# A change to a kernel

A Trainium2 kernel in raw Bass. Each change is traced through the code before it is run; then its result is given, and at the end why.

## The inputs

From the reference program:

~~~python
kernel_name = 'mk_perceiver_d1_seqx_r8_c9bd00'
~~~

The reference program's inputs, by name, type and shape:

~~~text
x: float32 [16, 32, 512]
ctx_4096: float32 [16, 512, 512]
L0_xattn_Wq: float32 [512, 512]
L0_xattn_Wk: float32 [512, 128]
L0_xattn_Wv: float32 [512, 128]
L0_xattn_Wo: float32 [512, 512]
L0_attn_Wq: float32 [512, 512]
L0_attn_Wk: float32 [512, 128]
L0_attn_Wv: float32 [512, 128]
L0_attn_Wo: float32 [512, 512]
L0_ffn_weight_q3: int8 [8192, 12]
L0_ffn_weight_norm: float32 [8192, 1]
L0_ffn_bias: float32 [512]
~~~

## The kernel

This version passes the check below. Parts that the changes do not touch are left out, as marked.

~~~python
from contextlib import ExitStack
import numpy as np
import concourse.bass as bass
from concourse import mybir
from concourse.alu_op_type import AluOpType as ALU
F32 = mybir.dt.float32
F32R = mybir.dt.float32r
BF16 = mybir.dt.bfloat16
I32 = mybir.dt.int32
U8 = mybir.dt.uint8
ACT = mybir.ActivationFunctionType
AX = mybir.AxisListType.X
P = 128
B, S, D, KEYS = 16, 32, 512, 512
HEADS, G, HD = 32, 8, 16
R = HEADS // G
KV = G * HD
C = D // P
KT = KEYS // P
TOK = B * S
TILES = TOK // P
BPT = P // S
GS = 32
SCALE = float(HD) ** -0.5
EPS = 1e-5
MASKED = -1e30
NGRP = D * TILES // GS
NTRIP = NGRP * GS // 8
K_PART = (0, 0, 0, 1, 1, 2)
Q_PART = (0, 1, 2, 0, 1, 0)
SLOTS = len(K_PART)
STACK = SLOTS * HD
HALF = G // 2
MROWS = 3 * HALF
ROWS = STACK + MROWS
VW = HD + 1
def constants():
    inv = (1.0 / np.float32(10000.0) ** (np.arange(0, HD, 2, dtype=np.float32)[: HD // 2] / np.float32(HD))).astype(np.float32)
    ang = np.arange(S, dtype=np.float32)[:, None] * inv[None, :]
    cos, sin = np.cos(ang).astype(np.float32), np.sin(ang).astype(np.float32)
    rope = np.stack([np.concatenate([cos, cos], 1), np.concatenate([-sin, sin], 1)], 1)
    rope = np.tile(rope, (P // S, 1, 1)).astype(np.float32)
# ... lines 43 to 52 left out
def perceiver(nc, x_d, ctx_d, xwq_d, xwk_d, xwv_d, xwo_d, swq_d, swk_d, swv_d, swo_d, q3_d, norm_d, bias_d,
              rope_d, causal_d, group_mask_d, batch_mask_d, sel_d, ident_d, out_d):
    kscr = nc.dram_tensor("kscr", [2, SLOTS, KV, KEYS], BF16).ap()
    qscr = nc.dram_tensor("qscr", [B, SLOTS, KV, P], BF16).ap()
    xf = x_d.rearrange("b s d -> (b s) d").rearrange("(t p) d -> p t d", p=P)
    of = out_d.rearrange("b s d -> (b s) d").rearrange("(t p) d -> t p d", p=P)
    with ExitStack() as ctx:
        def sb(name, shape, dt=F32):
            return ctx.enter_context(nc.sbuf_tensor(name, shape, dt))
        def sem(name):
            return ctx.enter_context(nc.semaphore(name))
        ident = sb("ident_sb", [P, P])
# ... lines 65 to 71 left out
        wkv_h = sb("wkv_h", [P, 2, C, KV], F32R)
        wkv_l = sb("wkv_l", [P, 2, C, KV], F32R)
        wo = sb("wo", [P, R, D])
        swq = sb("swq", [P, C, D])
        wT = sb("wT", [P, C, D])
        cx = sb("cx", [P, 2, KT, D])
        cT_h = sb("cT_h", [P, C, KEYS], F32R)
        cT_l = sb("cT_l", [P, C, KEYS], F32R)
        kparts = sb("kparts", [P, 2, 3, KEYS], BF16)
        kres = sb("kres", [P, 2, KEYS])
        vT = sb("vT", [P, KEYS])
        vaug = sb("vaug", [P, 4, KT, G, VW])
# ... lines 84 to 86 left out
        negmax = sb("negmax", [P, 2, G])
        maxres = sb("maxres", [P, 2, HALF])
        mparts = sb("mparts", [P, 2, 3, HALF], BF16)
        pT = sb("pT", [P, 4, KT, P])
        rden = sb("rden", [P, 2, G])
        o_sb = sb("o_sb", [P, 2, G, HD])
        oT = sb("oT", [P, TILES, R, P])
        xs = sb("xs", [P, TILES, D])
        st = sb("st", [P, TILES, 6])
# ... lines 96 to 99 left out
        region = sb("region", [P, 11264])
        def carve(sizes):
            at, parts = 0, []
            for size in sizes:
                parts.append(region[:, at:at + size])
                at += size
            assert at <= 11264
            return parts
        xwq, xhT, xh, qparts, wnat = carve((2048, 2048, 2048, 3072, 2048))
        xwq = xwq.rearrange("p (c n) -> p c n", c=C)
        xhT = xhT.rearrange("p (c n) -> p c n", c=C)
        xh = xh.rearrange("p (t n) -> p t n", t=TILES)
        qparts = qparts.bitcast(BF16).rearrange("p (k b r t) -> p k b r t", k=3, b=B, r=R)
        swkv, swo, x1, xn, xnT, rot_a, rot_b, q2T, kbd, sm, vbd, o2, o2T, p2 = carve(
            (1024, 2048, 512, 512, 512, 640, 640, 512, 1024, 512, 512, 512, 512, 1024))
        swkv = swkv.rearrange("p (c n) -> p c n", c=C)
        swo = swo.rearrange("p (r n) -> p r n", r=R)
        xnT = xnT.rearrange("p (c n) -> p c n", c=C)
        q2T = q2T.rearrange("p (b n) -> p b n", b=BPT)
        kbd = kbd.rearrange("p (b g k) -> p b g k", b=BPT, g=G)
        sm = sm.rearrange("p (b g k) -> p b g k", b=2, g=G)
        vbd = vbd.rearrange("p (g b d) -> p g b d", g=G, b=BPT)
        o2 = o2.rearrange("p (b g d) -> p b g d", b=BPT, g=G)
        o2T = o2T.rearrange("p (r b t) -> p r b t", r=R, b=BPT)
        p2 = p2.rearrange("p (g b k) -> p g b k", g=G, b=BPT)
# ... lines 125 to 134 left out
        def bank(name):
            return ctx.enter_context(nc.psum_tensor(name, [P, 512], F32))
        b_t = bank("b_t")
        b_x = bank("b_x")
        b_kv = bank("b_kv")
        b_s = bank("b_s")
        b_c = [bank(f"b_c{i}") for i in range(2)]
        b_d = bank("b_d")
        b_y = bank("b_y")
        names = """wkv_loaded consts_loaded ident_loaded x_loaded xwq_loaded sel_loaded packed_loaded
            wkv_high wkv_split identh_ready ones_ready ctx_transposed ctx_high ctx_low k_summed v_chunk k_high k_res
            k_mid k_low vT_ready v_transposed v_ready s_ready max_ready mpart_high mpart_res mpart_mid mpart_ready
            m_transposed mrows_ready st_ready exp_ready pv_ready rden_ready o_ready o_transposed oT_ready
            ln1_step ln1_var ln1_std xh_ready xh_transposed xhT_ready q_summed q_high q_res q_mid q_low
            wq_ordered zeros_ready unpack_step unpacked w_scaled w_step w_ready w_transposed wT_ready weights_loaded tail_weights_loaded
            wo_summed x1_ready ln_stats ln_aggr ln_var ln_std ln_rstd xn_ready xn_transposed xnT_ready
# ... lines 151 to 155 left out
        (wkv_loaded, consts_loaded, ident_loaded, x_loaded, xwq_loaded, sel_loaded, packed_loaded,
         wkv_high, wkv_split, identh_ready, ones_ready, ctx_transposed, ctx_high, ctx_low, k_summed, v_chunk, k_high, k_res,
         k_mid, k_low, vT_ready, v_transposed, v_ready, s_ready, max_ready, mpart_high, mpart_res, mpart_mid, mpart_ready,
         m_transposed, mrows_ready, st_ready, exp_ready, pv_ready, rden_ready, o_ready, o_transposed, oT_ready,
         ln1_step, ln1_var, ln1_std, xh_ready, xh_transposed, xhT_ready, q_summed, q_high, q_res, q_mid, q_low,
         wq_ordered, zeros_ready, unpack_step, unpacked, w_scaled, w_step, w_ready, w_transposed, wT_ready, weights_loaded, tail_weights_loaded,
         wo_summed, x1_ready, ln_stats, ln_aggr, ln_var, ln_std, ln_rstd, xn_ready, xn_transposed, xnT_ready,
# ... lines 163 to 167 left out
        k_stored = [sem(f"k_stored{i}") for i in range(2)]
# ... lines 169 to 171 left out
        FIRST, LAST, TRIPS = -2, B + 1, 3
# ... lines 173 to 182 left out
        def looped(trip):
            return not isinstance(trip, int)
        def live(m, trip):
            return looped(trip) or 0 <= m < B
        def wait(eng, semaphore, per, m, extra, trip):
            base = per * m + extra
            if looped(trip):
                assert base >= 0
                eng.wait_ge(semaphore, 4 * per * trip + base)
            elif base > 0:
                eng.wait_ge(semaphore, base)
        def wait_ring(eng, semaphores, m, trip, dmas=1):
            ring = len(semaphores)
            base = 16 * dmas * (m // ring + 1)
            if looped(trip):
                eng.wait_ge(semaphores[m % ring], 16 * dmas * (4 // ring) * trip + base)
            elif m >= 0:
                eng.wait_ge(semaphores[m % ring], base)
        def count(eng, semaphore, value):
            if value > 0:
                eng.wait_ge(semaphore, value)
        block = ctx.enter_context(nc.Block())
        @block.sync
        def _(sp):
# ... lines 207 to 216 left out
            def slot(n, trip):
                m = n + 1
                if looped(trip):
                    through, transposed, split, stored = (
                        sp.snap(step * trip + base) for step, base in
                        ((4 * G, G * (n - 1) + 1), (4 * C, C * m + C), (4, m + 1), (32 * SLOTS, 16 * SLOTS * (m // 2 + 1))))
                else:
                    through, transposed, split, stored = G * (n - 1) + 1, C * m + C, m + 1, 16 * SLOTS * (m // 2 + 1)
                if live(m, trip):
                    if looped(trip) or n >= 1:
                        sp.wait_ge(st_ready, through)
                    sp.wait_ge(k_high, split)
                    sp.wait_ge(k_low, split)
                    for s, part in enumerate(K_PART):
                        sp.dma_start(kscr[m % 2, s], kparts[:, m % 2, part]).then_inc(k_stored[m % 2], 16)
                if live(n + 3, trip):
                    if looped(trip) or m >= 0:
                        sp.wait_ge(ctx_transposed, transposed)
                    load_ctx(n + 3, trip)
                if live(m, trip):
                    sp.wait_ge(k_stored[m % 2], stored)
                    if not looped(trip) and m == 0:
                        sp.wait_ge(q_summed, R)
                    if not looped(trip) and m in (2, 3):
                        sp.wait_ge(unpacked, 1)
                    sp.dma_start(kstack[0:STACK, m % 4],
                                 kscr[m % 2].rearrange("s (d g) n -> (s d) g n", g=G)).then_inc(kstack_loaded[m % 4], 16)
                    if looped(trip) or m > 0:
                        load_qstack(m, trip)
            def between(n):
                if n == -1:
                    sp.wait_ge(q_high, R)
                    sp.wait_ge(q_low, R)
                    for t in range(TILES):
                        bs = slice(BPT * t, BPT * t + BPT)
                        for s, part in enumerate(Q_PART):
                            sp.dma_start(qscr[bs, s].rearrange("b p n -> p b n"),
                                         qparts[:, part, bs].rearrange("p b r t -> p b (r t)")).then_inc(q_stored[t], 16)
                        if t == 0:
                            sp.wait_ge(q_stored[0], 16 * SLOTS)
                            load_qstack(0, 0)
                if n == 0:
                    for t in range(1, TILES):
                        sp.wait_ge(q_stored[t], 16 * SLOTS)
                    sp.wait_ge(w_transposed, C)
                    sp.dma_start(swkv[:, :, 0:KV], swk_d.rearrange("(c p) n -> p c n", p=P)).then_inc(tail_weights_loaded, 16)
                    sp.dma_start(swkv[:, :, KV:2 * KV], swv_d.rearrange("(c p) n -> p c n", p=P)).then_inc(tail_weights_loaded, 16)
                    for g in range(G):
                        sp.dma_start(swo[HD * g:HD * g + HD],
                                     swo_d[R * HD * g:R * HD * (g + 1)].rearrange("(r d) n -> d r n", r=R)).then_inc(tail_weights_loaded, 16)
            slots(sp, slot, 1, between)
            for t in range(TILES):
                sp.wait_ge(out_ready, t + 1)
                sp.dma_start(of[t], xn).then_inc(out_stored, 16)
            sp.wait_ge(out_stored, 16 * TILES)
        @block.gpsimd
        def _(pool):
# ... lines 274 to 280 left out
            def key_parts(m, trip):
                wait(pool, k_res, 1, m, 1, trip)
                wait_ring(pool, k_stored, m - 2, trip, SLOTS)
                nc.gpsimd.tensor_tensor(kparts[:, m % 2, 1], kres[:, m % 2], zeros[:], ALU.add).then_inc(k_mid, 1)
                wait(pool, k_mid, 1, m, 1, trip)
                nc.gpsimd.tensor_tensor(kparts[:, m % 2, 2], kres[:, m % 2], kparts[:, m % 2, 1], ALU.subtract).then_inc(k_low, 1)
            def max_parts(m, half, trip):
                nm = negmax[:, m % 2, HALF * half:HALF * half + HALF]
                wait(pool, max_ready, G, m, HALF * (half + 1), trip)
                wait(pool, m_transposed, 2, m - 1, half + 1, trip)
                nc.gpsimd.tensor_tensor(mparts[:, half, 0], nm, zeros[:, 0:HALF], ALU.add).then_inc(mpart_high, 1)
                wait(pool, mpart_high, 2, m, half + 1, trip)
                nc.gpsimd.tensor_tensor(maxres[:, half], nm, mparts[:, half, 0], ALU.subtract).then_inc(mpart_res, 1)
                wait(pool, mpart_res, 2, m, half + 1, trip)
                nc.gpsimd.tensor_tensor(mparts[:, half, 1], maxres[:, half], zeros[:, 0:HALF], ALU.add).then_inc(mpart_mid, 1)
                wait(pool, mpart_mid, 2, m, half + 1, trip)
                nc.gpsimd.tensor_tensor(mparts[:, half, 2], maxres[:, half], mparts[:, half, 1], ALU.subtract).then_inc(mpart_ready, 1)
            def slot(n, trip):
                if live(n - 1, trip):
                    max_parts(n - 1, 1, trip)
                if live(n, trip):
                    max_parts(n, 0, trip)
                if live(n + 2, trip):
                    key_parts(n + 2, trip)
            def between(n):
                if n == -2:
                    for r in range(R):
                        res = xh[:, r].rearrange("p (b t) -> p b t", t=S)
                        pool.wait_ge(q_res, r + 1)
                        nc.gpsimd.tensor_copy(qparts[:, 1, :, r], res).then_inc(q_mid, 1)
                        pool.wait_ge(q_mid, r + 1)
                        nc.gpsimd.tensor_tensor(qparts[:, 2, :, r], res, qparts[:, 1, :, r], ALU.subtract).then_inc(q_low, 1)
                if n == -1:
                    wide = wnat.rearrange("p (n k) -> p n k", k=GS)
                    pool.wait_ge(packed_loaded, 32)
                    nc.gpsimd.tensor_scalar(wnorm[:, 1], wnorm[:, 0], 2.0, None, ALU.mult).then_inc(w_scaled, 1)
                    pool.wait_ge(w_scaled, 1)
                    pool.wait_ge(unpacked, 1)
                    nc.gpsimd.tensor_tensor(wide, wide, wnorm[:, 1].unsqueeze(2).to_broadcast([P, NGRP, GS]), ALU.mult).then_inc(w_step, 1)
                    pool.wait_ge(w_step, 1)
                    nc.gpsimd.tensor_tensor(wide, wide, wnorm[:, 0].unsqueeze(2).to_broadcast([P, NGRP, GS]), ALU.subtract).then_inc(w_ready, 1)
# ... lines 322 to 336 left out
        def _(act):
# ... lines 338 to 346 left out
            nc.scalar.activation(wkv_h[:, 0].rearrange("p c (d g) -> p c d g", g=G),
                                 wkv_raw[:, 0].rearrange("p c (g d) -> p c d g", g=G), ACT.Copy).then_inc(wkv_high, 1)
            nc.scalar.activation(wkv_h[:, 1], wkv_raw[:, 1], ACT.Copy).then_inc(wkv_high, 1)
            act.wait_ge(ident_loaded, 16)
            nc.scalar.activation(ident_h[:], ident[:], ACT.Copy).then_inc(identh_ready, 1)
            def max_rows(m, half, trip):
                wait(act, m_transposed, 2, m, half + 1, trip)
                nc.scalar.activation(qstack[STACK:ROWS, m % 4, HALF * half:HALF * half + HALF],
                                     b_x[STACK:ROWS, 0:P // 2].bitcast(BF16).unsqueeze(1).to_broadcast([MROWS, HALF, P]),
                                     ACT.Copy).then_inc(mrows_ready, 1)
            def slot(n, trip):
                for g in range(G):
                    if g < C and live(n + 2, trip):
                        m = n + 2
                        wait(act, ctx_transposed, C, m, g + 1, trip)
                        wait(act, v_chunk, C, m - 1, g + 1, trip)
                        nc.scalar.activation(cT_h[:, g], b_t[:], ACT.Copy).then_inc(ctx_high, 1)
                    if g == 0 and live(n + 1, trip):
                        m = n + 1
                        wait(act, v_chunk, C, m, C, trip)
                        wait(act, v_transposed, 1, m, 0, trip)
                        nc.scalar.activation(vT[:], b_kv[:], ACT.Copy).then_inc(vT_ready, 1)
                    if live(n - 1, trip):
                        m = n - 1
                        wait(act, st_ready, G, m, g + 1, trip)
                        wait(act, pv_ready, G, m, g - 3, trip)
                        nc.scalar.activation(pT[:, g % 4], b_c[g % 2][:].rearrange("p (a n) -> p a n", a=KT),
                                             ACT.Exp, scale=SCALE).then_inc(exp_ready, 1)
                    if g == 1 and live(n - 1, trip):
                        max_rows(n - 1, 1, trip)
                    if g == 5 and live(n + 2, trip):
                        m = n + 2
                        wait(act, k_summed, 1, m, 1, trip)
                        wait_ring(act, k_stored, m - 2, trip, SLOTS)
                        nc.scalar.activation(kparts[:, m % 2, 0], b_kv[:], ACT.Copy).then_inc(k_high, 1)
                    if g == 6 and live(n, trip):
                        max_rows(n, 0, trip)
                    if not looped(trip) and n == 0 and g >= 4:
                        act.wait_ge(w_transposed, g - 3)
                        nc.scalar.activation(wT[:, g - 4], b_y[:], ACT.Copy).then_inc(wT_ready, 1)
            def between(n):
                if n == -2:
                    act.wait_ge(ln1_var, 1)
                    nc.scalar.activation(rstd[:], mv[:, :, 1], ACT.Sqrt).then_inc(ln1_std, 1)
                    for t in range(TILES):
                        act.wait_ge(xh_transposed, t + 1)
                        nc.scalar.activation(xhT[:, :, P * t:P * t + P], (b_x, b_y)[t % 2][:].rearrange("p (c n) -> p c n", c=C),
                                             ACT.Copy).then_inc(xhT_ready, 1)
                    for r in range(R):
                        act.wait_ge(q_summed, r + 1)
                        nc.scalar.activation(qparts[:, 0, :, r], b_c[r % 2][:].rearrange("p (b t) -> p b t", t=S),
                                             ACT.Copy).then_inc(q_high, 1)
                    for g in range(G):
                        act.dma_start(wo[HD * g:HD * g + HD],
                                      xwo_d[R * HD * g:R * HD * (g + 1)].rearrange("(r d) n -> d r n", r=R)).then_inc(weights_loaded, 16)
                    act.dma_start(swq[:], swq_d.rearrange("(c p) n -> p c n", p=P)).then_inc(weights_loaded, 16)
                    act.wait_ge(unpacked, 1)
                    for i in (0, 2, 3):
                        act.dma_start(kstack[STACK:ROWS, i].bitcast(I32), sel_d).then_inc(sel_loaded, 16)
# ... lines 406 to 431 left out
        def _(dve):
            dve.wait_ge(wkv_high, 2)
            nc.vector.tensor_tensor(wkv_l[:, 0].rearrange("p c (d g) -> p c d g", g=G),
                                    wkv_raw[:, 0].rearrange("p c (g d) -> p c d g", g=G),
                                    wkv_h[:, 0].rearrange("p c (d g) -> p c d g", g=G).bitcast(F32), ALU.subtract).then_inc(wkv_split, 1)
            nc.vector.tensor_tensor(wkv_l[:, 1], wkv_raw[:, 1], wkv_h[:, 1].bitcast(F32), ALU.subtract).then_inc(wkv_split, 1)
            def normalise(m, trip):
                acc = b_d[:, 0:G * VW].rearrange("p (g v) -> p g v", v=VW)
                wait(dve, pv_ready, G, m, G, trip)
                nc.vector.reciprocal(rden[:, m % 2], acc[:, :, HD]).then_inc(rden_ready, 1)
                wait(dve, rden_ready, 1, m, 1, trip)
                nc.vector.tensor_tensor(o_sb[:, m % 2], acc[:, :, 0:HD],
                                        rden[:, m % 2].unsqueeze(2).to_broadcast([P, G, HD]), ALU.mult).then_inc(o_ready, 1)
            def slot(n, trip):
                for g in range(G):
                    if g < C and live(n + 2, trip):
                        m = n + 2
                        wait(dve, ctx_high, C, m, g + 1, trip)
                        nc.vector.tensor_tensor(cT_l[:, g], b_t[:], cT_h[:, g].bitcast(F32), ALU.subtract).then_inc(ctx_low, 1)
                    if live(n, trip):
                        wait(dve, s_ready, G, n, g + 1, trip)
                        if g % HALF == 0:
                            wait(dve, mpart_res, 2, n - 2, g // HALF + 1, trip)
                        nc.vector.tensor_reduce(negmax[:, n % 2, g:g + 1], b_s[:], AX, ALU.max, negate=True).then_inc(max_ready, 1)
                    if g == 1 and live(n - 2, trip):
                        normalise(n - 2, trip)
                    if g == 3 and live(n - 2, trip):
                        m = n - 2
                        wait(dve, o_transposed, 1, m, 1, trip)
                        tile = m // BPT + trip
                        nc.vector.tensor_copy(oT[:, tile, :, S * (m % BPT):S * (m % BPT) + S],
                                              b_x[:, 0:P].rearrange("p (r t) -> p r t", r=R)).then_inc(oT_ready, 1)
                    if g == 4 and live(n + 1, trip):
                        m = n + 1
                        wait(dve, v_transposed, 1, m, 1, trip)
                        nc.vector.tensor_copy(vaug[:, m % 4, :, :, 0:HD],
                                              b_x[:].rearrange("p (a g d) -> p a g d", a=KT, g=G)).then_inc(v_ready, 1)
                    if g == 5 and live(n + 2, trip):
                        m = n + 2
                        wait(dve, k_high, 1, m, 1, trip)
                        wait(dve, k_low, 1, m - 2, 1, trip)
                        nc.vector.tensor_tensor(kres[:, m % 2], b_kv[:], kparts[:, m % 2, 0], ALU.subtract).then_inc(k_res, 1)
            def between(n):
                if n == -2:
                    dve.wait_ge(x_loaded, 16)
# ... lines 477 to 494 left out
                    SHR, SHL, AND, OR = ALU.logical_shift_right, ALU.logical_shift_left, ALU.bitwise_and, ALU.bitwise_or
# ... lines 496 to 583 left out
        def _(pe):
            def ctx_chunk(m, c, trip):
                if c == 0:
                    wait_ring(pe, ctx_loaded, m, trip)
                wait(pe, ctx_low, C, m, c, trip)
                for a in range(KT):
                    last = nc.tensor.transpose(b_t[:, P * a:P * a + P], cx[:, m % 2, a, P * c:P * c + P], ident[:])
                last.then_inc(ctx_transposed, 1)
            def project(m, which, c, trip):
                wait(pe, ctx_low, C, m, c + 1, trip)
                if c == 0:
                    if which == 0:
                        wait(pe, vT_ready, 1, m, 0, trip)
                    else:
                        wait(pe, k_res, 1, m, 1, trip)
                nc.tensor.matmul(b_kv[:], wkv_h[:, which, c], cT_h[:, c], start=(c == 0), stop=False)
                nc.tensor.matmul(b_kv[:], wkv_l[:, which, c], cT_h[:, c], start=False, stop=False)
                last = nc.tensor.matmul(b_kv[:], wkv_h[:, which, c], cT_l[:, c], start=False, stop=(c == C - 1))
                if which == 1:
                    last.then_inc(v_chunk, 1)
                elif c == C - 1:
                    last.then_inc(k_summed, 1)
            def max_rows(m, half, trip):
                wait(pe, mpart_ready, 2, m, half + 1, trip)
                nc.tensor.transpose(b_x[STACK:ROWS, 0:P // 2].bitcast(BF16),
                                    mparts[:, half].rearrange("p k j -> p (k j)"), ident_h[:]).then_inc(m_transposed, 1)
            def times_v(m, g, trip):
                wait(pe, exp_ready, G, m, g + 1, trip)
                if g == 0:
                    wait(pe, v_ready, 1, m, 1, trip)
                    wait(pe, o_ready, 1, m, 0, trip)
                for a in range(KT):
                    last = nc.tensor.matmul(b_d[:, VW * g:VW * g + VW], pT[:, g % 4, a], vaug[:, m % 4, a, g],
                                            start=(a == 0), stop=(a == KT - 1))
                last.then_inc(pv_ready, 1)
            def slot(n, trip):
                for g in range(G):
                    if g == 0 and live(n + 1, trip):
                        project(n + 1, 1, C - 1, trip)
                    if live(n, trip):
                        if g == 0:
                            wait_ring(pe, kstack_loaded, n, trip)
                            wait_ring(pe, qstack_loaded, n, trip)
                        wait(pe, max_ready, G, n, g, trip)
                        nc.tensor.matmul(b_s[:], qstack[0:STACK, n % 4, g], kstack[0:STACK, n % 4, g],
                                         start=True, stop=True).then_inc(s_ready, 1)
                    if g < C and live(n + 2, trip):
                        ctx_chunk(n + 2, g, trip)
                    if live(n - 1, trip):
                        m = n - 1
                        wait(pe, exp_ready, G, m, g - 1, trip)
                        if g % HALF == 0:
                            wait(pe, mrows_ready, 2, m, g // HALF + 1, trip)
                        for a in range(KT):
                            last = nc.tensor.matmul(b_c[g % 2][:, P * a:P * a + P], kstack[0:ROWS, m % 4, g, P * a:P * a + P],
                                                    qstack[0:ROWS, m % 4, g], start=True, stop=True)
                        last.then_inc(st_ready, 1)
                    m, behind = (n - 1, g - 1) if g else (n - 2, G - 1)
                    if live(m, trip):
                        times_v(m, behind, trip)
                    if g == 1 and live(n - 1, trip):
                        wait(pe, mrows_ready, 2, n - 1, 1, trip)
                        max_rows(n - 1, 1, trip)
                    if g == 3 and live(n - 2, trip):
                        m = n - 2
                        wait(pe, o_ready, 1, m, 1, trip)
                        if live(n - 1, trip):
                            wait(pe, mrows_ready, 2, n - 1, 2, trip)
                        nc.tensor.transpose(b_x[:, 0:P], o_sb[:, m % 2].rearrange("p g d -> p (g d)"), ident[:]).then_inc(o_transposed, 1)
                    if g == 4 and live(n + 1, trip):
                        m = n + 1
                        wait(pe, vT_ready, 1, m, 1, trip)
                        wait(pe, v_ready, 1, m, 0, trip)
                        if live(n - 1, trip):
                            wait(pe, mrows_ready, 2, n - 1, 2, trip)
                        if live(n - 2, trip):
                            wait(pe, oT_ready, 1, n - 2, 1, trip)
                        for a in range(KT):
                            last = nc.tensor.transpose(b_x[:, P * a:P * a + P], vT[:, P * a:P * a + P], ident[:])
                        last.then_inc(v_transposed, 1)
                    if g == 6 and live(n, trip):
                        if live(n + 1, trip):
                            wait(pe, v_ready, 1, n + 1, 1, trip)
                        elif live(n - 2, trip):
                            wait(pe, oT_ready, 1, n - 2, 1, trip)
                        if not looped(trip) and n == 0:
                            pe.wait_ge(identh_ready, 1)
                            pe.wait_ge(sel_loaded, 64)
                        max_rows(n, 0, trip)
                    if not looped(trip) and n == 0 and g >= 4:
                        pe.wait_ge(w_ready, 1)
                        count(pe, wT_ready, g - 4)
                        for t in range(TILES):
                            at = D * t + P * (g - 4)
                            last = nc.tensor.transpose(b_y[:, P * t:P * t + P], wnat[:, at:at + P], ident[:])
                        last.then_inc(w_transposed, 1)
                    if g >= 1 and live(n + 2, trip):
                        if not looped(trip) and n == -2 and g == 1:
                            pe.wait_ge(wkv_split, 2)
                        project(n + 2, (g - 1) // C, (g - 1) % C, trip)
            def between(n):
                if n == -2:
                    for t in range(TILES):
                        pe.wait_ge(xh_ready, t + 1)
                        count(pe, xhT_ready, t - 1)
                        for c in range(C):
                            last = nc.tensor.transpose((b_x, b_y)[t % 2][:, P * c:P * c + P], xh[:, t, P * c:P * c + P], ident[:])
                        last.then_inc(xh_transposed, 1)
                    pe.wait_ge(xhT_ready, TILES)
                    pe.wait_ge(wq_ordered, C)
                    for r in range(R):
                        count(pe, q_res, r - 1)
                        for c in range(C):
                            last = nc.tensor.matmul(b_c[r % 2][:], wq_dg[:, c, r], xhT[:, c], start=(c == 0), stop=(c == C - 1))
                        last.then_inc(q_summed, 1)
                    pe.wait_ge(q_res, R)
# ... lines 700 to 758 left out
_INS = ["x", "ctx_4096", "L0_xattn_Wq", "L0_xattn_Wk", "L0_xattn_Wv", "L0_xattn_Wo", "L0_attn_Wq", "L0_attn_Wk",
        "L0_attn_Wv", "L0_attn_Wo", "L0_ffn_weight_q3", "L0_ffn_weight_norm", "L0_ffn_bias"]
def kernel(**inputs):
# ... lines 762 to 771 left out
    for name, a in arrays.items():
        feeds[f"in_{name}_dram"] = a
        args.append(nc.dram_tensor(f"in_{name}_dram", a.shape, _mybir.dt.from_np(a.dtype), kind="ExternalInput").ap())
    out = nc.dram_tensor("out_dram", (B, S, D), F32, kind="ExternalOutput").ap()
# ... lines 776 to 779 left out
~~~

## The check

Each version is built for the chip and then run in the instruction-level simulator with its race detector on. The run must end, and the outputs must be finite and agree with the reference within bounds. A version can fail by a data race, a semaphore race, a deadlock, NaN or inf, wrong values, a read of memory that it has not written, or a refusal by the build. The simulator fills memory that was never written with NaN and refuses most reads of bytes that still belong to an earlier tile. The race detector takes semaphore waits and drains, with what follows from them, as order. Queue order serves between TensorE's matmuls and transposes, except in the row-tile case below; on another engine it does not order a compute instruction's write after an earlier compute instruction's read, whatever the distance. It also counts as data races, when nothing orders them, two engines on one PSUM bank and 32-partition quadrant, reads included; two matmuls from different row tiles of one tiling mode into one bank and quadrant; and two Pool instructions in which different Q7 cores both read or both write the same 16 partitions, the cores being counted from each operand's start partition. A wait on an engine's compute instruction covers its earlier compute instructions. Most reads of SBUF or PSUM bytes last written under another tensor's name are refused, padding included.

## Change 1, to the kernel above

~~~diff
--- before.py
+++ after.py
@@ -33,7 +33,7 @@
 HALF = G // 2
 MROWS = 3 * HALF
 ROWS = STACK + MROWS
-VW = HD + 1
+VW = 2 * HD
 def constants():
     inv = (1.0 / np.float32(10000.0) ** (np.arange(0, HD, 2, dtype=np.float32)[: HD // 2] / np.float32(HD))).astype(np.float32)
     ang = np.arange(S, dtype=np.float32)[:, None] * inv[None, :]
@@ -87,8 +87,8 @@
         negmax = sb("negmax", [P, 2, G])
         maxres = sb("maxres", [P, 2, HALF])
         mparts = sb("mparts", [P, 2, 3, HALF], BF16)
-        pT = sb("pT", [P, 4, KT, P])
         rden = sb("rden", [P, 2, G])
+        o_raw = sb("o_raw", [P, 2, P])
         o_sb = sb("o_sb", [P, 2, G, HD])
         oT = sb("oT", [P, TILES, R, P])
         xs = sb("xs", [P, TILES, D])
@@ -106,12 +106,13 @@
             assert at <= 11264
             return parts
         xwq, xhT, xh, qparts, wnat = carve((2048, 2048, 2048, 3072, 2048))
+        pT = region[:, 0:G * KT * P].rearrange("p (g a n) -> p g a n", g=G, a=KT)
         xwq = xwq.rearrange("p (c n) -> p c n", c=C)
         xhT = xhT.rearrange("p (c n) -> p c n", c=C)
         xh = xh.rearrange("p (t n) -> p t n", t=TILES)
         qparts = qparts.bitcast(BF16).rearrange("p (k b r t) -> p k b r t", k=3, b=B, r=R)
-        swkv, swo, x1, xn, xnT, rot_a, rot_b, q2T, kbd, sm, vbd, o2, o2T, p2 = carve(
-            (1024, 2048, 512, 512, 512, 640, 640, 512, 1024, 512, 512, 512, 512, 1024))
+        x1, xn, xnT, rot_a, rot_b, kbd, _, swkv, swo, q2T, sm, vbd, o2, o2T, p2 = carve(
+            (512, 512, 512, 640, 640, 1024, 256, 1024, 2048, 512, 512, 512, 512, 512, 1024))
         swkv = swkv.rearrange("p (c n) -> p c n", c=C)
         swo = swo.rearrange("p (r n) -> p r n", r=R)
         xnT = xnT.rearrange("p (c n) -> p c n", c=C)
@@ -136,15 +137,17 @@
             return ctx.enter_context(nc.psum_tensor(name, [P, 512], F32))
         b_t = bank("b_t")
         b_x = bank("b_x")
-        b_kv = bank("b_kv")
+        b_k = bank("b_k")
+        b_v = bank("b_v")
         b_s = bank("b_s")
         b_c = [bank(f"b_c{i}") for i in range(2)]
         b_d = bank("b_d")
-        b_y = bank("b_y")
+        b_y = b_t
+        MCOL = 2 * P
         names = """wkv_loaded consts_loaded ident_loaded x_loaded xwq_loaded sel_loaded packed_loaded
             wkv_high wkv_split identh_ready ones_ready ctx_transposed ctx_high ctx_low k_summed v_chunk k_high k_res
             k_mid k_low vT_ready v_transposed v_ready s_ready max_ready mpart_high mpart_res mpart_mid mpart_ready
-            m_transposed mrows_ready st_ready exp_ready pv_ready rden_ready o_ready o_transposed oT_ready
+            m_transposed mrows_ready st_ready exp_ready pv_ready oraw_ready oraw_transposed rden_ready o_ready o_transposed oT_ready
             ln1_step ln1_var ln1_std xh_ready xh_transposed xhT_ready q_summed q_high q_res q_mid q_low
             wq_ordered zeros_ready unpack_step unpacked w_scaled w_step w_ready w_transposed wT_ready weights_loaded tail_weights_loaded
             wo_summed x1_ready ln_stats ln_aggr ln_var ln_std ln_rstd xn_ready xn_transposed xnT_ready
@@ -156,7 +159,7 @@
         (wkv_loaded, consts_loaded, ident_loaded, x_loaded, xwq_loaded, sel_loaded, packed_loaded,
          wkv_high, wkv_split, identh_ready, ones_ready, ctx_transposed, ctx_high, ctx_low, k_summed, v_chunk, k_high, k_res,
          k_mid, k_low, vT_ready, v_transposed, v_ready, s_ready, max_ready, mpart_high, mpart_res, mpart_mid, mpart_ready,
-         m_transposed, mrows_ready, st_ready, exp_ready, pv_ready, rden_ready, o_ready, o_transposed, oT_ready,
+         m_transposed, mrows_ready, st_ready, exp_ready, pv_ready, oraw_ready, oraw_transposed, rden_ready, o_ready, o_transposed, oT_ready,
          ln1_step, ln1_var, ln1_std, xh_ready, xh_transposed, xhT_ready, q_summed, q_high, q_res, q_mid, q_low,
          wq_ordered, zeros_ready, unpack_step, unpacked, w_scaled, w_step, w_ready, w_transposed, wT_ready, weights_loaded, tail_weights_loaded,
          wo_summed, x1_ready, ln_stats, ln_aggr, ln_var, ln_std, ln_rstd, xn_ready, xn_transposed, xnT_ready,
@@ -258,7 +261,6 @@
                 if n == 0:
                     for t in range(1, TILES):
                         sp.wait_ge(q_stored[t], 16 * SLOTS)
-                    sp.wait_ge(w_transposed, C)
                     sp.dma_start(swkv[:, :, 0:KV], swk_d.rearrange("(c p) n -> p c n", p=P)).then_inc(tail_weights_loaded, 16)
                     sp.dma_start(swkv[:, :, KV:2 * KV], swv_d.rearrange("(c p) n -> p c n", p=P)).then_inc(tail_weights_loaded, 16)
                     for g in range(G):
@@ -298,10 +300,10 @@
             def slot(n, trip):
                 if live(n - 1, trip):
                     max_parts(n - 1, 1, trip)
+                if live(n + 1, trip):
+                    key_parts(n + 1, trip)
                 if live(n, trip):
                     max_parts(n, 0, trip)
-                if live(n + 2, trip):
-                    key_parts(n + 2, trip)
             def between(n):
                 if n == -2:
                     for r in range(R):
@@ -352,45 +354,50 @@
             def max_rows(m, half, trip):
                 wait(act, m_transposed, 2, m, half + 1, trip)
                 nc.scalar.activation(qstack[STACK:ROWS, m % 4, HALF * half:HALF * half + HALF],
-                                     b_x[STACK:ROWS, 0:P // 2].bitcast(BF16).unsqueeze(1).to_broadcast([MROWS, HALF, P]),
+                                     b_x[STACK:ROWS, MCOL:MCOL + P // 2].bitcast(BF16).unsqueeze(1).to_broadcast([MROWS, HALF, P]),
                                      ACT.Copy).then_inc(mrows_ready, 1)
             def slot(n, trip):
                 for g in range(G):
-                    if g < C and live(n + 2, trip):
-                        m = n + 2
-                        wait(act, ctx_transposed, C, m, g + 1, trip)
-                        wait(act, v_chunk, C, m - 1, g + 1, trip)
-                        nc.scalar.activation(cT_h[:, g], b_t[:], ACT.Copy).then_inc(ctx_high, 1)
                     if g == 0 and live(n + 1, trip):
+                        m = n + 1
+                        wait(act, k_summed, 1, m, 1, trip)
+                        wait_ring(act, k_stored, m - 2, trip, SLOTS)
+                        nc.scalar.activation(kparts[:, m % 2, 0], b_k[:], ACT.Copy).then_inc(k_high, 1)
+                    if g == 1 and live(n + 1, trip):
                         m = n + 1
                         wait(act, v_chunk, C, m, C, trip)
                         wait(act, v_transposed, 1, m, 0, trip)
-                        nc.scalar.activation(vT[:], b_kv[:], ACT.Copy).then_inc(vT_ready, 1)
+                        nc.scalar.activation(vT[:], b_v[:], ACT.Copy).then_inc(vT_ready, 1)
+                    if g % 2 == 0 and live(n + 2, trip):
+                        m, c = n + 2, g // 2
+                        wait(act, ctx_transposed, C, m, c + 1, trip)
+                        wait(act, v_chunk, C, m - 1, c + 1, trip)
+                        nc.scalar.activation(cT_h[:, c], b_t[:], ACT.Copy).then_inc(ctx_high, 1)
                     if live(n - 1, trip):
                         m = n - 1
                         wait(act, st_ready, G, m, g + 1, trip)
-                        wait(act, pv_ready, G, m, g - 3, trip)
-                        nc.scalar.activation(pT[:, g % 4], b_c[g % 2][:].rearrange("p (a n) -> p a n", a=KT),
+                        wait(act, pv_ready, 2, m - 1, g // HALF + 1, trip)
+                        nc.scalar.activation(pT[:, g], b_c[g % 2][:].rearrange("p (a n) -> p a n", a=KT),
                                              ACT.Exp, scale=SCALE).then_inc(exp_ready, 1)
-                    if g == 1 and live(n - 1, trip):
+                    if g == 2 and live(n - 1, trip):
                         max_rows(n - 1, 1, trip)
-                    if g == 5 and live(n + 2, trip):
-                        m = n + 2
-                        wait(act, k_summed, 1, m, 1, trip)
-                        wait_ring(act, k_stored, m - 2, trip, SLOTS)
-                        nc.scalar.activation(kparts[:, m % 2, 0], b_kv[:], ACT.Copy).then_inc(k_high, 1)
-                    if g == 6 and live(n, trip):
+                    if g == 2 and live(n - 2, trip):
+                        m = n - 2
+                        wait(act, pv_ready, 2, m, 2, trip)
+                        wait(act, oraw_transposed, 1, m, 0, trip)
+                        nc.scalar.activation(o_raw[:], b_d[:, 0:2 * P].rearrange("p (h n) -> p h n", h=2), ACT.Copy).then_inc(oraw_ready, 1)
+                    if g == 7 and live(n, trip):
                         max_rows(n, 0, trip)
-                    if not looped(trip) and n == 0 and g >= 4:
-                        act.wait_ge(w_transposed, g - 3)
-                        nc.scalar.activation(wT[:, g - 4], b_y[:], ACT.Copy).then_inc(wT_ready, 1)
+                    if n == B - 2 and g < C:
+                        act.wait_ge(w_transposed, g + 1)
+                        nc.scalar.activation(wT[:, g], b_y[:], ACT.Copy).then_inc(wT_ready, 1)
             def between(n):
                 if n == -2:
                     act.wait_ge(ln1_var, 1)
                     nc.scalar.activation(rstd[:], mv[:, :, 1], ACT.Sqrt).then_inc(ln1_std, 1)
                     for t in range(TILES):
                         act.wait_ge(xh_transposed, t + 1)
-                        nc.scalar.activation(xhT[:, :, P * t:P * t + P], (b_x, b_y)[t % 2][:].rearrange("p (c n) -> p c n", c=C),
+                        nc.scalar.activation(xhT[:, :, P * t:P * t + P], (b_x, b_s)[t % 2][:].rearrange("p (c n) -> p c n", c=C),
                                              ACT.Copy).then_inc(xhT_ready, 1)
                     for r in range(R):
                         act.wait_ge(q_summed, r + 1)
@@ -436,41 +443,41 @@
                                     wkv_h[:, 0].rearrange("p c (d g) -> p c d g", g=G).bitcast(F32), ALU.subtract).then_inc(wkv_split, 1)
             nc.vector.tensor_tensor(wkv_l[:, 1], wkv_raw[:, 1], wkv_h[:, 1].bitcast(F32), ALU.subtract).then_inc(wkv_split, 1)
             def normalise(m, trip):
-                acc = b_d[:, 0:G * VW].rearrange("p (g v) -> p g v", v=VW)
-                wait(dve, pv_ready, G, m, G, trip)
+                acc = b_d[:, 2 * P:].rearrange("p (g v) -> p g v", v=VW)
+                wait(dve, oraw_transposed, 1, m, 1, trip)
                 nc.vector.reciprocal(rden[:, m % 2], acc[:, :, HD]).then_inc(rden_ready, 1)
                 wait(dve, rden_ready, 1, m, 1, trip)
                 nc.vector.tensor_tensor(o_sb[:, m % 2], acc[:, :, 0:HD],
                                         rden[:, m % 2].unsqueeze(2).to_broadcast([P, G, HD]), ALU.mult).then_inc(o_ready, 1)
             def slot(n, trip):
                 for g in range(G):
-                    if g < C and live(n + 2, trip):
-                        m = n + 2
-                        wait(dve, ctx_high, C, m, g + 1, trip)
-                        nc.vector.tensor_tensor(cT_l[:, g], b_t[:], cT_h[:, g].bitcast(F32), ALU.subtract).then_inc(ctx_low, 1)
                     if live(n, trip):
                         wait(dve, s_ready, G, n, g + 1, trip)
                         if g % HALF == 0:
                             wait(dve, mpart_res, 2, n - 2, g // HALF + 1, trip)
                         nc.vector.tensor_reduce(negmax[:, n % 2, g:g + 1], b_s[:], AX, ALU.max, negate=True).then_inc(max_ready, 1)
-                    if g == 1 and live(n - 2, trip):
+                    if g == 0 and live(n + 1, trip):
+                        m = n + 1
+                        wait(dve, k_high, 1, m, 1, trip)
+                        wait(dve, k_low, 1, m - 2, 1, trip)
+                        nc.vector.tensor_tensor(kres[:, m % 2], b_k[:], kparts[:, m % 2, 0], ALU.subtract).then_inc(k_res, 1)
+                    if g == 4 and live(n + 1, trip):
+                        m = n + 1
+                        wait(dve, v_transposed, 1, m, 1, trip)
+                        nc.vector.tensor_copy(vaug[:, m % 4, :, :, 0:HD],
+                                              b_x[:].rearrange("p (a g d) -> p a g d", a=KT, g=G)).then_inc(v_ready, 1)
+                    if g % 2 == 0 and live(n + 2, trip):
+                        m, c = n + 2, g // 2
+                        wait(dve, ctx_high, C, m, c + 1, trip)
+                        nc.vector.tensor_tensor(cT_l[:, c], b_t[:], cT_h[:, c].bitcast(F32), ALU.subtract).then_inc(ctx_low, 1)
+                    if g == 5 and live(n - 2, trip):
                         normalise(n - 2, trip)
-                    if g == 3 and live(n - 2, trip):
+                    if g == 7 and live(n - 2, trip):
                         m = n - 2
                         wait(dve, o_transposed, 1, m, 1, trip)
                         tile = m // BPT + trip
                         nc.vector.tensor_copy(oT[:, tile, :, S * (m % BPT):S * (m % BPT) + S],
                                               b_x[:, 0:P].rearrange("p (r t) -> p r t", r=R)).then_inc(oT_ready, 1)
-                    if g == 4 and live(n + 1, trip):
-                        m = n + 1
-                        wait(dve, v_transposed, 1, m, 1, trip)
-                        nc.vector.tensor_copy(vaug[:, m % 4, :, :, 0:HD],
-                                              b_x[:].rearrange("p (a g d) -> p a g d", a=KT, g=G)).then_inc(v_ready, 1)
-                    if g == 5 and live(n + 2, trip):
-                        m = n + 2
-                        wait(dve, k_high, 1, m, 1, trip)
-                        wait(dve, k_low, 1, m - 2, 1, trip)
-                        nc.vector.tensor_tensor(kres[:, m % 2], b_kv[:], kparts[:, m % 2, 0], ALU.subtract).then_inc(k_res, 1)
             def between(n):
                 if n == -2:
                     dve.wait_ge(x_loaded, 16)
@@ -592,34 +599,32 @@
             def project(m, which, c, trip):
                 wait(pe, ctx_low, C, m, c + 1, trip)
                 if c == 0:
-                    if which == 0:
-                        wait(pe, vT_ready, 1, m, 0, trip)
-                    else:
-                        wait(pe, k_res, 1, m, 1, trip)
-                nc.tensor.matmul(b_kv[:], wkv_h[:, which, c], cT_h[:, c], start=(c == 0), stop=False)
-                nc.tensor.matmul(b_kv[:], wkv_l[:, which, c], cT_h[:, c], start=False, stop=False)
-                last = nc.tensor.matmul(b_kv[:], wkv_h[:, which, c], cT_l[:, c], start=False, stop=(c == C - 1))
+                    wait(pe, vT_ready if which else k_res, 1, m, 0, trip)
+                out = (b_k, b_v)[which][:]
+                nc.tensor.matmul(out, wkv_h[:, which, c], cT_h[:, c], start=(c == 0), stop=False)
+                nc.tensor.matmul(out, wkv_l[:, which, c], cT_h[:, c], start=False, stop=False)
+                last = nc.tensor.matmul(out, wkv_h[:, which, c], cT_l[:, c], start=False, stop=(c == C - 1))
                 if which == 1:
                     last.then_inc(v_chunk, 1)
                 elif c == C - 1:
                     last.then_inc(k_summed, 1)
             def max_rows(m, half, trip):
                 wait(pe, mpart_ready, 2, m, half + 1, trip)
-                nc.tensor.transpose(b_x[STACK:ROWS, 0:P // 2].bitcast(BF16),
+                nc.tensor.transpose(b_x[STACK:ROWS, MCOL:MCOL + P // 2].bitcast(BF16),
                                     mparts[:, half].rearrange("p k j -> p (k j)"), ident_h[:]).then_inc(m_transposed, 1)
-            def times_v(m, g, trip):
-                wait(pe, exp_ready, G, m, g + 1, trip)
-                if g == 0:
+            def times_v(m, half, trip):
+                wait(pe, exp_ready, G, m, HALF * (half + 1), trip)
+                if half == 0:
                     wait(pe, v_ready, 1, m, 1, trip)
-                    wait(pe, o_ready, 1, m, 0, trip)
+                    wait(pe, oraw_ready, 1, m, 0, trip)
                 for a in range(KT):
-                    last = nc.tensor.matmul(b_d[:, VW * g:VW * g + VW], pT[:, g % 4, a], vaug[:, m % 4, a, g],
-                                            start=(a == 0), stop=(a == KT - 1))
+                    for j in range(HALF):
+                        g = HALF * half + j
+                        last = nc.tensor.matmul(b_d[VW * j:VW * j + VW, P * half:P * half + P], vaug[:, m % 4, a, g],
+                                                pT[:, g, a], start=(a == 0), stop=(a == KT - 1))
                 last.then_inc(pv_ready, 1)
             def slot(n, trip):
                 for g in range(G):
-                    if g == 0 and live(n + 1, trip):
-                        project(n + 1, 1, C - 1, trip)
                     if live(n, trip):
                         if g == 0:
                             wait_ring(pe, kstack_loaded, n, trip)
@@ -627,8 +632,8 @@
                         wait(pe, max_ready, G, n, g, trip)
                         nc.tensor.matmul(b_s[:], qstack[0:STACK, n % 4, g], kstack[0:STACK, n % 4, g],
                                          start=True, stop=True).then_inc(s_ready, 1)
-                    if g < C and live(n + 2, trip):
-                        ctx_chunk(n + 2, g, trip)
+                    if g % 2 == 0 and live(n + 2, trip):
+                        ctx_chunk(n + 2, g // 2, trip)
                     if live(n - 1, trip):
                         m = n - 1
                         wait(pe, exp_ready, G, m, g - 1, trip)
@@ -638,56 +643,67 @@
                             last = nc.tensor.matmul(b_c[g % 2][:, P * a:P * a + P], kstack[0:ROWS, m % 4, g, P * a:P * a + P],
                                                     qstack[0:ROWS, m % 4, g], start=True, stop=True)
                         last.then_inc(st_ready, 1)
-                    m, behind = (n - 1, g - 1) if g else (n - 2, G - 1)
-                    if live(m, trip):
-                        times_v(m, behind, trip)
-                    if g == 1 and live(n - 1, trip):
+                    if g == 1 and live(n - 2, trip):
+                        times_v(n - 2, 1, trip)
+                    if g == 5 and live(n - 1, trip):
+                        times_v(n - 1, 0, trip)
+                    if g == 2 and live(n - 1, trip):
                         wait(pe, mrows_ready, 2, n - 1, 1, trip)
                         max_rows(n - 1, 1, trip)
-                    if g == 3 and live(n - 2, trip):
-                        m = n - 2
-                        wait(pe, o_ready, 1, m, 1, trip)
+                    if g == 3 and live(n + 1, trip):
+                        m = n + 1
+                        wait(pe, vT_ready, 1, m, 1, trip)
                         if live(n - 1, trip):
                             wait(pe, mrows_ready, 2, n - 1, 2, trip)
-                        nc.tensor.transpose(b_x[:, 0:P], o_sb[:, m % 2].rearrange("p g d -> p (g d)"), ident[:]).then_inc(o_transposed, 1)
-                    if g == 4 and live(n + 1, trip):
-                        m = n + 1
-                        wait(pe, vT_ready, 1, m, 1, trip)
-                        wait(pe, v_ready, 1, m, 0, trip)
-                        if live(n - 1, trip):
-                            wait(pe, mrows_ready, 2, n - 1, 2, trip)
-                        if live(n - 2, trip):
-                            wait(pe, oT_ready, 1, n - 2, 1, trip)
+                        if live(n - 3, trip):
+                            wait(pe, oT_ready, 1, n - 3, 1, trip)
                         for a in range(KT):
                             last = nc.tensor.transpose(b_x[:, P * a:P * a + P], vT[:, P * a:P * a + P], ident[:])
                         last.then_inc(v_transposed, 1)
-                    if g == 6 and live(n, trip):
+                    if g == 4 and live(n - 2, trip):
+                        m = n - 2
+                        wait(pe, oraw_ready, 1, m, 1, trip)
+                        wait(pe, o_ready, 1, m, 0, trip)
+                        for half in range(2):
+                            last = nc.tensor.transpose(b_d[:, P * (2 + half):P * (3 + half)], o_raw[:, half], ident[:])
+                        last.then_inc(oraw_transposed, 1)
+                    if g == 6:
                         if live(n + 1, trip):
                             wait(pe, v_ready, 1, n + 1, 1, trip)
-                        elif live(n - 2, trip):
-                            wait(pe, oT_ready, 1, n - 2, 1, trip)
-                        if not looped(trip) and n == 0:
-                            pe.wait_ge(identh_ready, 1)
-                            pe.wait_ge(sel_loaded, 64)
-                        max_rows(n, 0, trip)
-                    if not looped(trip) and n == 0 and g >= 4:
+                        if live(n - 2, trip):
+                            m = n - 2
+                            wait(pe, o_ready, 1, m, 1, trip)
+                            wait(pe, oT_ready, 1, m, 0, trip)
+                            nc.tensor.transpose(b_x[:, 0:P], o_sb[:, m % 2].rearrange("p g d -> p (g d)"), ident[:]).then_inc(o_transposed, 1)
+                        if live(n, trip):
+                            if not looped(trip) and n == 0:
+                                pe.wait_ge(identh_ready, 1)
+                                pe.wait_ge(sel_loaded, 64)
+                            wait(pe, mrows_ready, 2, n, 0, trip)
+                            max_rows(n, 0, trip)
+                    if n == B - 2 and g < C:
                         pe.wait_ge(w_ready, 1)
-                        count(pe, wT_ready, g - 4)
+                        pe.wait_ge(ctx_low, C * B)
+                        count(pe, wT_ready, g)
                         for t in range(TILES):
-                            at = D * t + P * (g - 4)
+                            at = D * t + P * g
                             last = nc.tensor.transpose(b_y[:, P * t:P * t + P], wnat[:, at:at + P], ident[:])
                         last.then_inc(w_transposed, 1)
-                    if g >= 1 and live(n + 2, trip):
-                        if not looped(trip) and n == -2 and g == 1:
-                            pe.wait_ge(wkv_split, 2)
-                        project(n + 2, (g - 1) // C, (g - 1) % C, trip)
+                    if not looped(trip) and n == -2 and g == 1:
+                        pe.wait_ge(wkv_split, 2)
+                    if g % 2 and live(n + 2, trip):
+                        project(n + 2, 0, g // 2, trip)
+                    if g == 0 and live(n + 1, trip):
+                        project(n + 1, 1, C - 1, trip)
+                    if g in (2, 4, 6) and live(n + 2, trip):
+                        project(n + 2, 1, g // 2 - 1, trip)
             def between(n):
                 if n == -2:
                     for t in range(TILES):
                         pe.wait_ge(xh_ready, t + 1)
                         count(pe, xhT_ready, t - 1)
                         for c in range(C):
-                            last = nc.tensor.transpose((b_x, b_y)[t % 2][:, P * c:P * c + P], xh[:, t, P * c:P * c + P], ident[:])
+                            last = nc.tensor.transpose((b_x, b_s)[t % 2][:, P * c:P * c + P], xh[:, t, P * c:P * c + P], ident[:])
                         last.then_inc(xh_transposed, 1)
                     pe.wait_ge(xhT_ready, TILES)
                     pe.wait_ge(wq_ordered, C)
~~~

### Trace

1. Hunks in order.
- VW becomes 32.
- pT leaves its own tensor for `region[:, 0:4096]`, with 8 slots; o_raw [P,2,P] is new.
- The tail carve is reordered.
- b_kv splits into b_k and b_v, b_y aliases b_t, and MCOL = 256.
- Semaphores oraw_ready and oraw_transposed are added.
- SP drops `wait_ge(w_transposed, C)`; Pool moves key_parts to n+1.
- ACT reorders k_high, vT and cT_h, counts pv_ready per half, adds the o_raw copy, and moves max_rows to g 2 and 7.
- DVE normalise reads b_d columns 256:512 at g=5; the oT copy moves to g=7.
- PE: times_v emits transposed halves into b_d, with new transposes of o_raw at g=4; the b_x order changes; the W transposes go to n=14; query setup uses b_s in place of b_y.

2. PSUM space: b_t, b_x, b_k, b_v, b_s, two b_c and b_d make eight banks of 2 KiB, which fills 16 KiB exactly. In SBUF, pT frees 4·4·128·4 = 8192 B. o_raw adds 1024 B, and vaug grows by 4·4·8·15·4 = 7680 B. Net growth is 512 B, small.

3. Is the new carve sound? 512·3 + 640·2 + 1024 + 256 = 4096, so swkv starts at 4096 and ends at 5120, swo ends at 7168, and q2T to p2 add 512·6 + 1024 = 4096, ending at 11264. The assert holds. The SP loads at n=0 cover xh and the start of qparts. The printed q_stored waits cover the qparts reads and, through q_low, the xh reads. They stay below wnat at 9216, so the removed w_transposed wait no longer guards an overlap.

4. pT occupies bytes formerly holding xwq and xhT, under the same tensor `region`. The first exp is at n=1. It waits for st_ready, whose PE matmuls follow the query matmuls in order. Reuse is guarded by `wait(act, pv_ready, 2, m - 1, g // HALF + 1, trip)`: slots 0..3 need half 0 of m-1, and slots 4..7 need half 1.

5. times_v shapes: stationary vaug is [128, 32], moving pT is [128, 128], and the output is b_d[32j:32j+32, 128 columns]. Four column tiles have start partitions 0, 32, 64 and 96, all legal. Interleaved groups sit in different quadrants, and the Trainium skill's page on PSUM scopes the start clear to bank × written quadrants, so j groups do not clear one another. Half 1 opens after half 0 is complete. vaug columns 17..31 are now read; the line that sets the ones is left out, so whether it covers HD:VW cannot be settled here.

6. Does any cycle of waits appear? At slot n, PE g=1 issues times_v(n-2, 1), which needs 8 exps of n-2, done in slot n-1. ACT g=2 copies o_raw after pv_ready 2(n-2)+2. PE g=4 waits for that copy, PE g=3 waits for vT from ACT g=1, PE g=6 waits for v_ready from DVE g=4 and for o_ready from DVE g=5. DVE g=5 needs s_ready from PE g=5, which is issued earlier. No cycle shows. With PE's loop body starting at n=2 or later, as its own `exp_ready ... g - 1` wait requires to satisfy the assert, the new oT_ready base n-3+1 is at least 0.

7. b_d has three users: PE writes (times_v, o_raw transposes), the ACT read at g=2 and the DVE reads at g=5. Is PE held away while DVE reads? Take n=2. PE g=4 transposes o_raw of m=0 into columns 256:512 and raises oraw_transposed to 1. DVE g=5 waits for that and runs the reciprocal and the multiply over all partitions of b_d. PE g=5 runs times_v(1, 0), writing b_d columns 0:128 in all quadrants.

8. PE's waits before that write are exp_ready ≥ 8+4 = 12, v_ready ≥ 2, and `wait(pe, oraw_ready, 1, m, 0, trip)` ≥ 1. That last one covers the ACT copy of m=0, not normalise(0). The old line here was `wait(pe, o_ready, 1, m, 0, trip)`, which did cover it. Could max_ready supply the order? At g=5 PE waits for max_ready ≥ 8·2+5 = 21, meaning reductions g=0..4; normalise sits after reduction g=5, number 22. PE's o_ready ≥ 1 for m=0 comes only at g=6.

9. Could the order run the other way, from times_v to normalise? Reduction g=5 waits for s_ready 22, whose matmul is issued before times_v(1,0) in the same PE step, and oraw_transposed belongs to g=4. Neither covers times_v. So the DVE reads and PE writes of b_d are unordered. Columns differ, but bank and quadrants are the same; the Trainium skill's PSUM page says collision goes by bank × quadrant, not address. This recurs at n=3, 4 and on to n=16.

10. b_x: at g=6 PE writes the o transpose, then max_rows(n, 0) at columns 256:320, partitions 96..107. Does the DVE oT copy at g=7 clash with that PE write? DVE's reduction g=7 waits for s_ready 8n+8, and that matmul follows max_rows in PE order, so this pair is closed.

11. ACT's max_rows(n, 0) at g=7 also reads b_x quadrant 3, waiting only on m_transposed 2n+1. DVE's oT copy reads all partitions, waiting on o_transposed. No semaphore links the two reads, and reads on one bank and quadrant count. That is a second unordered pair, from n=2.

12. Tail: at n=16, PE max_rows(15, 1) needs mpart_ready 32, hence max_ready 128. The oT copy of m=13 follows reduction 128, and the oT_ready wait at g=3 is not live. Another b_x pair stays open. In middle slots max_ready 8n+1 at PE g=1 closes it.

13. b_y as b_t at n=14: PE waits for `ctx_low, C * B` = 64 and counts wT_ready, so the aliasing is ordered.

14. The missing order on b_d at n=2 is present on every schedule and outranks the unseen ones line and the b_x pairs. The forecast is a data race in PSUM: times_v(1, 0) against normalise(0) in b_d.

Verdict before the run: it fails with a data race (chance of passing: 6 in 100).

### Result

The version failed with a data race.

~~~text
PsumBankConflict: PSUM bank conflict (core 0): DVE READ(b_d) and the earlier PE WRITE(b_d) both use PSUM bank 7, partitions 0-31, and nothing orders them: the earlier instruction is PE instruction #357 and engine DVE is only synchronized with PE instructions through #344.
Prior Instruction I-2582 :  PE Matmult out=[dt.float32@b_d_set:[[512, 32], [1, 128]]] in=[dt.float32@region_set+256:[[11264, 128], [1, 128]], dt.float32@vaug_set+1536:[[4096, 128], [1, 32]]] start_tensor_calc=False stop_tensor_calc=False tile_size=(128, 32) tile_position=(0, 0) 
Current Instruction I-1484 : DVE Reciprocal wait:S[oraw_transposed]>=R[DVE_tmp_1481] out=[dt.float32@rden_set:[[16, 128], [1, 8]]] in=[dt.float32@b_d_set+272:[[512, 128], [32, 8]]]  update:S[rden_ready]++1
~~~

## Trying a fix

Steps 7 and 8 found this: I-2582 is a `times_v(1, 0)` matmul, PE #357, against `normalise(0)`'s reciprocal, synchronized through #344. PE needs `o_ready` before `times_v`. Steps 11 and 12 show the same slip on `b_x`; ACT waiting for `oT_ready` before `max_rows(n, 0)` closes both.

~~~diff
--- before.py
+++ after.py
@@ -388,4 +388,6 @@
                         nc.scalar.activation(o_raw[:], b_d[:, 0:2 * P].rearrange("p (h n) -> p h n", h=2), ACT.Copy).then_inc(oraw_ready, 1)
                     if g == 7 and live(n, trip):
+                        if live(n - 2, trip):
+                            wait(act, oT_ready, 1, n - 2, 1, trip)
                         max_rows(n, 0, trip)
                     if n == B - 2 and g < C:
@@ -617,5 +619,5 @@
                 if half == 0:
                     wait(pe, v_ready, 1, m, 1, trip)
-                    wait(pe, oraw_ready, 1, m, 0, trip)
+                    wait(pe, o_ready, 1, m, 0, trip)
                 for a in range(KT):
                     for j in range(HALF):
~~~

At g=5 PE now waits until normalise(n-2) is done; its inputs, `s_ready` and `oraw_transposed`, are raised earlier in PE order, so no cycle forms. ACT's wait needs DVE's g=7 copy, whose inputs precede it too. The next `max_rows` on PE waits for `mrows_ready`, so it inherits that order, slot 16 included. The remaining risk is in left-out lines, chiefly the tail, where `b_y` and `b_t` are now one bank. Chance of passing: 77 in 100.

The patched version passed the check.

The run confirms that the patched version is free of reported races and ends with values within bounds, in the simulator and not on a chip. The `o_ready` wait cures the fault by real order. It gives up the overlap of `times_v(n-1, 0)` with `normalise(n-2)`, and ACT's `max_rows(n, 0)` now waits for DVE's copy of n-2 to `oT` wherever both are live. The ACT wait was not run alone, so its need rests on the code.

## Why change 1 failed

The deciding rule is in the check and in the Trainium skill's PSUM page: two engines on one bank and quadrant collide whatever the columns. Before the change, `wait(pe, o_ready, 1, m, 0, trip)` in `times_v` kept PE away until `normalise` had read `b_d`. The change waits for `oraw_ready` there, which covers only ACT's copy of `b_d`, while `normalise` reads the bank after that copy. On trn2 an actual overlap raises an error and colliding reads mostly return wrong data, so the result on a chip can be wrong.

The trace in hindsight. Steps 8 and 9 decided it.

Step 3 is false: "512·6 + 1024 = 4096, ending at 11264". After `swo` come five pieces of 512 (`q2T`, `sm`, `vbd`, `o2`, `o2T`) and `p2` of 1024, which is 3584, ending at 10752. The assert still holds.

Step 5 left the `vaug` ones open on a left-out line; the patched version keeps that `VW`, and it passes the simulator.

The pairs of steps 11 and 12 follow from the code, but no run reported them. In the patched version ACT's `oT_ready` wait orders both.

To carry over. When a PSUM bank gains a second reader on another engine, check that every pair of accesses by two engines to one quadrant of that bank is ordered, one way or the other, two reads included and even if the columns differ. A wait that is met by an earlier reader's increment does not cover a later reader.
